# A change to a kernel

A Trainium2 kernel in raw Bass. Each change is traced through the code before it is run; then its result is given, and at the end why.

## The inputs

From the reference program:

~~~python
kernel_name = 'mk_prb_d2_jaxref_r4_2d12f4'
~~~

The reference program's inputs, by name, type and shape:

~~~text
L0_attn_x: float32 [1, 2048, 512]
L0_attn_Wqkv: float32 [512, 1536]
L0_attn_bqkv: float32 [1536]
L0_attn_Wo: float32 [512, 512]
L0_attn_bo: float32 [512]
L0_ffn_Wg: float32 [2, 512]
L0_ffn_W0a: float32 [1024, 512]
L0_ffn_b0a: float32 [1024]
L0_ffn_W0b: float32 [512, 1024]
L0_ffn_b0b: float32 [512]
L0_ffn_W1a: float32 [1024, 512]
L0_ffn_b1a: float32 [1024]
L0_ffn_W1b: float32 [512, 1024]
L0_ffn_b1b: float32 [512]
L1_attn_log_decay: float32 [16]
L1_attn_Wq: float32 [512, 512]
L1_attn_Wk: float32 [512, 512]
L1_attn_Wv: float32 [512, 512]
L1_attn_Wo: float32 [512, 512]
L1_attn_Wg1: float32 [512, 32]
L1_attn_Wg2: float32 [32, 512]
L1_attn_norm_w: float32 [512]
L1_ffn_w1: float32 [1408, 512]
L1_ffn_w2: float32 [1408, 512]
L1_ffn_w3: float32 [512, 1408]
~~~

## The kernel

This version passes the check below. Parts that the changes do not touch are left out, as marked.

~~~python
from contextlib import ExitStack
import numpy as np
import concourse.bass as bass
from concourse import mybir
F32 = mybir.dt.float32
F32R = mybir.dt.float32r
BF16 = mybir.dt.bfloat16
ALU = mybir.AluOpType
ACT = mybir.ActivationFunctionType
AX = mybir.AxisListType
P = 128
T = 2048
D = 512
KT = D // P
CH = 512
NCH = T // CH
NH = 16
HD = D // NH
HPG = P // HD
TT = CH // P
QT = T // P
FH = 1024
FT = FH // P
GH = 1408
GT = GH // P
LN_EPS = 1e-5
NEG = -1e30
class Stage:
# ... lines 29 to 36 left out
    def sb(self, name, shape, dt=F32):
        return self.stack.enter_context(self.nc.sbuf_tensor(f"{self.name}_{name}", shape, dt))
    def ps(self, name, shape):
        return self.stack.enter_context(self.nc.psum_tensor(f"{self.name}_{name}", shape, F32))
    def sem(self, name):
        self.sems.append(self.nc.alloc_semaphore(f"{self.name}_{name}"))
# ... lines 43 to 45 left out
class Chain:
    def __init__(self, eng, sem, base):
        self.eng, self.sem, self.base, self.n = eng, sem, base, 0
    def link(self, ins):
        self.n += 1
        ins.then_inc(self.sem, 1)
        self.eng.wait_ge(self.sem, self.base + self.n)
def wait_alone(pool, sem, value, passed):
    pool.wait_ge(sem, value)
    pool.sem_inc(passed, 1)
def chunk_loop(eng):
    with eng.Fori(0, NCH // 2) as r:
        for par in range(2):
# ... lines 59 to 63 left out
class WeightSplit:
    def __init__(self, st, width, pieces, depth=4, stage=None):
# ... lines 66 to 71 left out
    def load(self, eng, j):
        src, hi, lo = self.pieces[j]
        if j >= self.depth:
            eng.wait_ge(self.lo_done, j - self.depth + 1)
        eng.dma_start(self.stage[j % self.depth][:, 0:src.shape[-1]], src).then_inc(self.loaded[j % self.depth], 16)
# ... lines 77 to 79 left out
    def hi(self, act, j):
        src, hi, lo = self.pieces[j]
        act.wait_ge(self.loaded[j % self.depth], 16 * (j // self.depth + 1))
        act.activation(hi, self.stage[j % self.depth][:, 0:src.shape[-1]], ACT.Copy).then_inc(self.hi_done, 1)
    def hi_all(self, act):
        for j in range(len(self.pieces)):
            self.hi(act, j)
    def lo(self, eng, j):
        src, hi, lo = self.pieces[j]
        eng.wait_ge(self.hi_done, j + 1)
# ... lines 90 to 96 left out
class Quantizer:
    WIDTH = GH // 2
    PIECES = D * GH // P // WIDTH
    def __init__(self, st, weights):
# ... lines 101 to 106 left out
        self.summed, self.moved, self.thr_set = st.sem("q_summed"), st.sem("q_moved"), st.sem("q_thr_set")
        self.cut, self.made, self.stored = st.sem("q_cut"), st.sem("q_made"), st.sem("q_stored")
    def run(self, pool):
        pieces = [0, 0]
        adds = [0]
        def step(ins):
            ins.then_inc(self.summed, 1)
            adds[0] += 1
            pool.wait_ge(self.summed, adds[0])
# ... lines 116 to 126 left out
        def load(src, k):
            pool.dma_start(self.raw[k % 2][:], pieces_of(src)[k]).then_inc(self.loaded[k % 2], 16)
            pieces[k % 2] += 1
        for j, (w_d, q_d, sums_d) in enumerate(self.weights):
# ... lines 131 to 157 left out
            for k in range(self.PIECES):
# ... lines 159 to 167 left out
                if n:
                    pool.wait_ge(self.stored, n * 16)
                pool.tensor_tensor(self.out[:], self.above[:], self.below[:], ALU.subtract).then_inc(self.made, 1)
                pool.wait_ge(self.made, n + 1)
                pool.dma_start(pieces_of(q_d)[k], self.out[:].bitcast(F32)).then_inc(self.stored, 16)
                if k + 2 < self.PIECES:
                    load(w_d, k + 2)
        pool.wait_ge(self.stored, len(self.weights) * self.PIECES * 16)
# ... lines 176 to 184 left out
    chain.link(dve.scalar_tensor_tensor(out=tmp, in0=var, scalar=eps, in1=tmp, op0=ALU.add, op1=ALU.mult))
# ... lines 186 to 191 left out
def normed_qkv_stage(nc, w_d, bqk_d, bv_d, x_d, xh_d, xl_d, qh_d, ql_d, kh_d, kl_d, v_d, alibi):
    NQK, NP = 2 * KT, 2 * KT + TT
    MEAN_AT, CENTER_AT, SQUARE_AT, VAR_AT, ROOT_AT, NORM_AT, LOW_AT = 0, 1, 1, 5, 5, 6, 9
    with Stage(nc, "qkv") as st:
        wh, wl = st.sb("wh", [P, KT, 3 * D], F32R), st.sb("wl", [P, KT, 3 * D], F32R)
        ws = WeightSplit(st, 3 * D, [(w_d[k * P:(k + 1) * P, :], wh[:, k, :], wl[:, k, :]) for k in range(KT)])
# ... lines 198 to 206 left out
        hi, lo = st.sb("hi", [P, 4, CH], F32R), st.sb("lo", [P, 4, CH], F32R)
# ... lines 208 to 223 left out
        LINKS = 5
        @block.sync
        def _(sp):
# ... lines 227 to 235 left out
            for c in range(NCH):
                sp.wait_ge(xl_ready, c + 1)
                for dst, src in ((xh_d, xh), (xl_d, xl)):
                    sp.dma_start(tok(feat(dst), c), src[c % 2][:].bitcast(F32)).then_inc(xn_stored[c % 2], 16)
                if c + 2 < NCH:
                    load_x(c + 2)
                for m in range(NQK):
                    sp.wait_ge(lo_ready, c * NQK + m + 1)
                    f = slice(m % KT * P, (m % KT + 1) * P)
                    for dst, src in ((qh_d, hi), (ql_d, lo)) if m < KT else ((kh_d, hi), (kl_d, lo)):
                        sp.dma_start(dst[f, c * CH:(c + 1) * CH], src[:, m % 4, :].bitcast(F32)
                                     ).then_inc(qk_stored[m % 4], 16)
                sp.wait_ge(taken, (c + 1) * NP)
                sp.dma_start(v_d[c * CH:(c + 1) * CH, :].rearrange("(t p) d -> p t d", p=P), vb[:]).then_inc(v_stored, 16)
# ... lines 250 to 253 left out
        def _(pe):
# ... lines 255 to 263 left out
            ws.wait(pe)
            for c in range(NCH):
                pe.wait_ge(xl_ready, c + 1)
                for m in range(NP):
# ... lines 268 to 270 left out
                    for k in range(KT):
                        edge = (k == 0, k == KT - 1)
                        if m < NQK:
                            s = slice(m * P, (m + 1) * P)
                            last = three_passes(pe, acc[:, m % 4, :], wh[:, k, s], wl[:, k, s],
                                                xh[c % 2][:, k, :], xl[c % 2][:, k, :], *edge)
                        else:
                            s = slice((m - NQK) * P, (m - NQK + 1) * P)
# ... lines 279 to 286 left out
        def _(act):
# ... lines 288 to 297 left out
            def xn_high(c):
# ... lines 299 to 302 left out
                act.activation(xh[c % 2][:], xc[:], ACT.Copy).then_inc(xh_ready, 1)
            act.wait_ge(ones_set, 2)
            square(0)
            ws.hi(act, 0)
            take_root(0)
            ws.hi(act, 1)
            xn_high(0)
            ws.hi(act, 2)
            ws.hi(act, 3)
            for c in range(NCH):
                for m in range(NQK):
# ... lines 314 to 317 left out
                    act.activation(hi[:, m % 4, :], full[:, m % 4, :], ACT.Copy).then_inc(hi_ready, 1)
# ... lines 319 to 326 left out
        def _(dve):
# ... lines 328 to 333 left out
            def normalize(c):
                dve.wait_ge(root_ready, c + 1)
                chain = Chain(dve, newton, c * LINKS)
                rsqrt_newton(dve, chain, inv[:], tmp[:], root[:], var[:, c % 2, :], LN_EPS)
                assert chain.n == LINKS
# ... lines 339 to 344 left out
            def low(n):
                dve.wait_ge(hi_ready, n + 1)
                dve.tensor_tensor(lo[:, n % 4, :], full[:, n % 4, :], hi[:, n % 4, :].bitcast(F32),
# ... lines 348 to 353 left out
            ws.lo(dve, 2)
            ws.lo(dve, 3)
            dve.wait_ge(b_in, 32)
            for c in range(NCH):
                for m in range(NP):
                    dve.wait_ge(made, c * NP + m + 1)
                    if m < NQK:
# ... lines 361 to 363 left out
                        dve.tensor_scalar(full[:, m % 4, :], acc[:, m % 4, :], bqk[:, m:m + 1],
                                          float(HD) ** -0.5 if m < KT else 1.0,
# ... lines 366 to 375 left out
                    if c + 1 < NCH:
                        if m == CENTER_AT:
                            center(c + 1)
                        if m == NORM_AT:
                            normalize(c + 1)
                        if m == LOW_AT:
                            xn_low(c + 1)
        @block.gpsimd
        def _(pool):
            def fold_x(c):
                pool.wait_ge(x_in[c % 2], (c // 2 + 1) * 16)
                if c:
                    pool.wait_ge(var_ready, c)
                fold_tiles(pool, fold, x[c % 2], folded, 2 * c)
            def fold_squares(c):
                pool.wait_ge(squared, c + 1)
                pool.wait_ge(mean_ready, c + 1)
                fold_tiles(pool, fold, sq, folded, 2 * c + 1)
            fold_x(0)
            fold_squares(0)
            ws.lo(pool, 0)
            ws.lo(pool, 1)
            for c in range(1, NCH):
                fold_x(c)
                fold_squares(c)
                for j, (src, dst) in list(enumerate(alibi))[c - 1:c]:
                    rows = rounded[0:src.shape[0], :]
                    pool.dma_start(rows.bitcast(F32), src).then_inc(al_in, 16)
                    pool.wait_ge(al_in, 16 * j + 16)
                    pool.tensor_copy(rows, rows.bitcast(F32)).then_inc(al_rounded, 1)
                    pool.wait_ge(al_rounded, j + 1)
                    pool.dma_start(dst, rows.bitcast(F32)).then_inc(al_stored, 16)
                    pool.wait_ge(al_stored, 16 * j + 16)
QROWS, SROWS, KROWS = 3 * HD, 3 * HD + 4, 3 * HD + 6
# ... lines 410 to 425 stand in the diff
        ident = st.sb("ident", [P, P], BF16)
# ... lines 427 to 439 stand in the diff
        outp = st.ps("outp", [P, 2, CH])
        cst_in, cst_ready = st.sem("cst_in"), st.sem("cst_ready")
        pair_in = [st.sem(f"pair_in{i}") for i in range(2)]
        v_in, row_in = ([st.sem(f"{n}{i}") for i in range(2)] for n in ("v_in", "row_in"))
        unit_made, unit_taken = st.sem("unit_made"), st.sem("unit_taken")
        max_step, rows_made, rows_ready = st.sem("max_step"), st.sem("rows_made"), st.sem("rows_ready")
# ... lines 446 to 647 stand in the diff
                ws.load(pool, j)
                if j:
                    ws.lo(pool, j - 1)
            ws.lo(pool, len(ahead) - 1)
            quantizer.run(pool)
def attention_constants():
    i, j = np.arange(P)[:, None], np.arange(P)[None, :]
    cst = np.stack([np.eye(P), np.where(j > i, NEG, 0.0), np.where(i > j, NEG, 0.0)], axis=1).astype(np.float32)
    slope = np.float32([1.0 / 2 ** (h / 2) for h in range(NH)])
    hi = (slope.view(np.uint32) & np.uint32(0xFFFFF000)).view(np.float32)
    lo = slope - hi
    pos = np.arange(T, dtype=np.float32)
    one = np.ones(T, np.float32)
    q = np.stack([np.stack([-pos, hi[h] * one, -pos, lo[h] * one]) for h in range(NH)])
    k = np.stack([np.stack([hi[h] * one, pos, lo[h] * one, pos, one, one]) for h in range(NH)])
    return cst, q.reshape(NH * 4, T), k.reshape(NH * 6, T)
class ExpertWeights:
    def __init__(self, st, wa_d, wb_d, wo_d=None):
        self.wah, self.wal = st.sb("wah", [P, KT, FH], F32R), st.sb("wal", [P, KT, FH], F32R)
        self.wbh, self.wbl = st.sb("wbh", [P, FT, D], F32R), st.sb("wbl", [P, FT, D], F32R)
        self.pieces = [(wa_d[k * P:(k + 1) * P, :], self.wah[:, k, :], self.wal[:, k, :]) for k in range(KT)]
        self.pieces += [(wb_d[f * P:(f + 1) * P, :], self.wbh[:, f, :], self.wbl[:, f, :]) for f in range(FT)]
        if wo_d is not None:
            self.woh, self.wol = st.sb("woh", [P, KT, D], F32R), st.sb("wol", [P, KT, D], F32R)
            self.pieces += [(wo_d[k * P:(k + 1) * P, :], self.woh[:, k, :], self.wol[:, k, :]) for k in range(KT)]
def expert_stage(nc, name, expert, act_fn, w, split, wg_d, bias_d, xh_d, xl_d, resid_d, out_d,
                 att_d=None, sum_d=None, inv_d=None, zh_d=None, zl_d=None):
    proj, norm = att_d is not None, zh_d is not None
    wah, wal, wbh, wbl = w.wah, w.wal, w.wbh, w.wbl
    MEAN_AT, CENTER_AT, SQUARE_AT, VAR_AT, ROOT_AT, INVERT_AT = 1, 2, 3, 3, 5, 5
    BIAS_AT, RESID_AT, SPLIT_AT = 3, 4, 6
    with Stage(nc, name) as st:
        if proj:
            woh, wol = w.woh, w.wol
# ... lines 682 to 684 left out
            sums = st.sb("sums", [P, NH * T // P])
            sum_in, inverted, inv_out = st.sem("sum_in"), st.sem("inverted"), st.sem("inv_out")
            inv_in, at_normed = st.sem("inv_in"), st.sem("at_normed")
            by_rows = [d.rearrange("h (a b) -> (h a) b", b=NH * T // P) for d in (sum_d, inv_d)]
        if split:
            ws = WeightSplit(st, FH, w.pieces)
        if norm:
# ... lines 692 to 701 left out
            LINKS = 5
# ... lines 703 to 724 left out
        stored, y_free = st.sem("stored"), st.sem("y_free")
        passed = st.sem("passed")
        block = st.block()
        LEAD = 2 * FT
        def scale(eng, c):
            eng.wait_ge(newton, (c + 1) * LINKS)
            eng.wait_ge(squared, c + 1)
            eng.tensor_tensor(yc[:], yc[:], rinv[:].rearrange("p (a t) -> p a t", a=1).to_broadcast([P, KT, CH]),
                              ALU.mult).then_inc(normed, 1)
        def z_low(eng, c):
            eng.wait_ge(zh_ready, c + 1)
            eng.tensor_tensor(zl[:], yc[:], zh[:].bitcast(F32), ALU.subtract).then_inc(zl_ready, 1)
        def chunks(eng):
            return ((c // 2, c % 2, c) for c in range(NCH)) if norm else chunk_loop(eng)
        @block.sync
        def _(sp):
            if proj:
                sp.dma_start(sums[:], by_rows[0]).then_inc(sum_in, 16)
            sp.dma_start(wg[:], wg_d).then_inc(s_in, 16)
            sp.dma_start(bias[:], bias_d).then_inc(s_in, 16)
            if split:
                for j in range(KT):
                    ws.load(sp, j)
            for r, par, c in chunks(sp):
# ... lines 749 to 751 left out
                if split and c == 0:
                    for j in range(KT, len(w.pieces)):
                        ws.load(sp, j)
                if proj:
                    sp.wait_ge(at_lo, c + 1)
                    sp.dma_start(at[par][:], tok(feat(att_d), c)).then_inc(at_in[par], 16)
                    sp.wait_ge(inv_out, 16)
                    sp.wait_ge(at_normed, c + 1)
                    for h in range(NH):
                        s = slice(h % HPG * HD, (h % HPG + 1) * HD)
                        sp.dma_start(inv[s, h // HPG, :], inv_d[h:h + 1, bass.ds(c * CH, CH)].to_broadcast([HD, CH])
# ... lines 763 to 766 left out
        def _(pe):
# ... lines 768 to 773 left out
            pe.sem_inc(downed, LEAD)
            if proj:
                pe.sem_inc(at_used, 1)
# ... lines 777 to 779 left out
            if split:
                ws.wait(pe, KT)
            for r, par, c in chunks(pe):
                def up_product(f):
                    pe.wait_ge(activated, c * FT + f + 1)
                    for k in range(KT):
                        s = slice(f * P, (f + 1) * P)
# ... lines 787 to 789 left out
                def down_product(f):
                    if split:
                        ws.wait(pe, KT + f + 1)
                    pe.wait_ge(lo_ready, c * FT + f + 3)
                    for m in range(KT):
                        s = slice(m * P, (m + 1) * P)
# ... lines 796 to 827 left out
        def _(act):
# ... lines 829 to 834 left out
            def z_high(c):
# ... lines 836 to 838 left out
                act.activation(zh[:], yc[:], ACT.Copy).then_inc(zh_ready, 1)
            act.sem_inc(activated, 2)
            if proj:
                act.sem_inc(stored, 16)
                act.wait_ge(inverted, 1)
                act.dma_start(by_rows[1], sums[:]).then_inc(inv_out, 16)
# ... lines 845 to 849 left out
            for r, par, c in chunks(act):
                def high(f):
                    act.wait_ge(hmasked, c * FT + f + 3)
                    act.wait_ge(downed, c * FT + f - 1 + LEAD)
                    act.activation(hh[:, f % 2, :], masked[:, f % 2, :], ACT.Copy).then_inc(hi_ready, 1)
                for f in range(FT):
# ... lines 856 to 862 left out
                    if proj and f == SPLIT_AT:
                        act.wait_ge(at_normed, c + 2)
                        act.wait_ge(at_used, c + 1)
                        act.activation(ath[:], at[par][:], ACT.Copy).then_inc(at_hi, 1)
# ... lines 867 to 872 left out
                if proj:
                    act.wait_ge(added, c + 2)
                    act.dma_start(tok(feat(out_d), c), y[:]).then_inc(stored, 16)
# ... lines 876 to 880 left out
        def _(dve):
# ... lines 882 to 887 left out
            def invert(c):
# ... lines 889 to 891 left out
                chain = Chain(dve, newton, c * LINKS)
# ... lines 893 to 897 left out
            dve.sem_inc(masks, 1)
            dve.sem_inc(hmasked, 2)
            dve.sem_inc(lo_ready, 2)
            dve.sem_inc(added, 1)
            dve.sem_inc(resided, 1)
# ... lines 903 to 905 left out
            if proj:
                dve.sem_inc(at_lo, 2)
                dve.wait_ge(sum_in, 16)
                dve.reciprocal(sums[:], sums[:]).then_inc(inverted, 1)
# ... lines 910 to 917 left out
            for r, par, c in chunks(dve):
# ... lines 919 to 927 left out
                for f in range(FT):
# ... lines 929 to 937 left out
                    if f == BIAS_AT:
                        if proj:
                            dve.wait_ge(stored, c * 16 + 16)
# ... lines 941 to 951 left out
                    if norm and c and f == INVERT_AT:
                        chain = invert(c - 1)
# ... lines 954 to 956 left out
                dve.wait_ge(downed, c * FT + FT + LEAD)
# ... lines 958 to 967 left out
        def _(pool):
# ... lines 969 to 984 left out
            pool.sem_inc(biased, KT)
            if proj:
                pool.sem_inc(at_normed, 1)
                for r, par, c in chunks(pool):
                    wait_alone(pool, at_in[par], r * 16 + 16, passed)
                    wait_alone(pool, inv_in, (c + 1) * NH * 16, passed)
                    pool.tensor_tensor(at[par][:], at[par][:], inv[:], ALU.mult).then_inc(at_normed, 1)
                pool.wait_ge(stored, NCH * 16 + 16)
                return
            pool.sem_inc(y_free, 1)
            if split:
                ws.lo_all(pool)
            for r, par, c in chunks(pool):
# ... lines 998 to 1003 left out
                pool.dma_start(tok(feat(out_d), c), y[:]).then_inc(stored, 16)
                pool.wait_ge(stored, c * 16 + 16)
                if norm and c:
                    pool.wait_ge(z_stored, c * 32)
                pool.sem_inc(y_free, 1)
# ... lines 1009 to 1012 left out
def glu_stage(nc, w1_d, w2_d, w3_d, xh_d, xl_d, resid_d, out_d):
    LOAD = 3
    with Stage(nc, "glu") as st:
# ... lines 1016 to 1030 left out
        added, y_ready, stored, y_free = st.sem("added"), st.sem("y_ready"), st.sem("stored"), st.sem("y_free")
        passed = st.sem("passed")
        block = st.block()
        LEAD = 2 * GT
        def load_weights(eng, i):
            fs = slice(loads[i][0] * P, (loads[i][-1] + 1) * P)
            for w, w_d in ((w1, w1_d), (w2, w2_d)):
                eng.dma_start(w[:, :, fs].bitcast(F32), w_d[:, fs].rearrange("(k p) n -> p k n", p=P)).then_inc(up_in[i], 16)
# ... lines 1039 to 1041 left out
        def _(sp):
# ... lines 1043 to 1050 left out
        def _(pe):
            pe.sem_inc(downed, LEAD)
# ... lines 1053 to 1081 left out
        def _(act):
# ... lines 1083 to 1085 left out
            for r, par, c in chunk_loop(act):
                def high(f):
                    n = par * GT + f
                    act.wait_ge(hid_ready, c * GT + f + 3)
                    act.wait_ge(downed, c * GT + f - 1 + LEAD)
                    act.activation(hh[:, n % 2, :], hid[:, n % 2, :], ACT.Copy).then_inc(hi_ready, 1)
# ... lines 1092 to 1098 left out
        def _(dve):
            dve.sem_inc(hid_ready, 2)
            dve.sem_inc(lo_ready, 2)
            dve.sem_inc(added, 1)
            dve.sem_inc(y_ready, 1)
            for r, par, c in chunk_loop(dve):
# ... lines 1105 to 1117 left out
                dve.wait_ge(downed, c * GT + GT + LEAD)
                dve.tensor_tensor(y[:], resid[:], down[:], ALU.add).then_inc(added, 1)
                dve.wait_ge(added, c + 2)
                dve.sem_inc(y_ready, 1)
        @block.gpsimd
        def _(pool):
            pool.sem_inc(y_free, 1)
            for r, par, c in chunk_loop(pool):
                wait_alone(pool, added, c + 2, passed)
                pool.dma_start(tok(feat(out_d), c), y[:]).then_inc(stored, 16)
                pool.wait_ge(stored, c * 16 + 16)
                pool.sem_inc(y_free, 1)
# ... lines 1130 to 1151 left out
def lightning_stage(nc, cst_d, w_d, wg1_d, wg2_d, decay_p_d, decay_f_d, norm_w_d, xh_d, xl_d, resid_d, out_d):
    with Stage(nc, "lin") as st:
        NC = 4 * P + HD + KT * P + P + 1
        cst = st.sb("cst", [P, NC])
        at = np.cumsum([0, P, P, P, P, HD, KT * P, P, 1])
        dist, causal, cpos, diag, msel, spread, ident, kpos = (cst[:, a:b] for a, b in zip(at[:-1], at[1:]))
# ... lines 1158 to 1171 left out
        kt_, kd = st.sb("kt", [P, KT, CH]), st.sb("kd", [P, KT, TT, P])
# ... lines 1173 to 1183 left out
        ws = WeightSplit(st, D, [p for n in order for p in pieces[n]],
# ... lines 1185 to 1197 left out
        stored = st.sem("stored")
        block = st.block()
        LINKS = 5
# ... lines 1201 to 1203 left out
        def wait_taken(eng, kind, c, n=0):
            e, count = rg.taken(kind, c, n)
            eng.wait_ge(taken[e], count)
        def arrived(eng, kind, c, n=0):
            eng.wait_ge(made, rg.made(kind, c, n))
            return bank(kind, c, n)
        @block.sync
        def _(sp):
            for dst, src in ((cst, cst_d), (ld_p, decay_p_d), (ld_f, decay_f_d), (nw, norm_w_d)):
                sp.dma_start(dst[:], src).then_inc(s_in, 16)
# ... lines 1214 to 1216 left out
            sp.dma_start(g2[0:HD, :], wg2_d).then_inc(g2_in, 16)
            for c in range(NCH):
# ... lines 1219 to 1222 left out
                if c == 0:
                    for j in range(KT, len(ws.pieces)):
                        ws.load(sp, j)
                    ws.wait(sp)
                else:
                    wait_taken(sp, "out", c - 1, KT - 1)
                    sp.dma_start(tok(feat(out_d), c - 1), y[:]).then_inc(stored, 16)
                    sp.wait_ge(stored, c * 16)
                sp.dma_start(y[:], tok(feat(resid_d), c)).then_inc(r_in, 16)
            wait_taken(sp, "out", NCH - 1, KT - 1)
            sp.dma_start(tok(feat(out_d), NCH - 1), y[:]).then_inc(stored, 16)
            sp.wait_ge(stored, NCH * 16)
        @block.tensor
        def _(pe):
# ... lines 1237 to 1262 left out
            def output(c):
                ws.wait(pe)
# ... lines 1265 to 1271 left out
            def score(c, i):
                t, g = divmod(i, KT)
                pe.wait_ge(qblk_ready, c * NI + i + 1)
                pe.matmul(slot("score", c, i), kt_[:, g, t * P:(t + 1) * P],
                          qblk[:, t % 2, g].rearrange("p h c -> p (h c)"), start=True, stop=True).then_inc(made, 1)
            def attend(c, i):
# ... lines 1278 to 1281 left out
                wait_taken(pe, "score", c, i)
                if i == 0:
# ... lines 1284 to 1287 left out
                    wait_taken(pe, "v", c, TT - 1)
# ... lines 1289 to 1294 left out
                if t == 0:
                    wait_taken(pe, "turn", c, g)
# ... lines 1297 to 1303 left out
            for c in range(NCH):
                pe.wait_ge(x_in, c * 32 + 32)
                ws.wait(pe, KT)
# ... lines 1307 to 1310 left out
                ws.wait(pe, 2 * KT)
# ... lines 1312 to 1315 left out
                ws.wait(pe, 3 * KT)
# ... lines 1317 to 1321 left out
                ws.wait(pe, 4 * KT)
# ... lines 1323 to 1346 left out
        def _(act):
            def take(dst, fn, kind, c, n=0):
                act.activation(dst, arrived(act, kind, c, n), fn).then_inc(taken["act"], 1)
# ... lines 1350 to 1355 left out
            def high(c):
                if c:
                    act.wait_ge(made, rg.made("out", c - 1, KT - 1))
                for g in range(KT):
                    act.wait_ge(normed, c * KT + g + 1)
                    act.activation(ogh[:, g, :], og[:, g, :], ACT.Copy).then_inc(hi_ready, 1)
            def split(names):
# ... lines 1363 to 1407 left out
        def _(dve):
# ... lines 1409 to 1412 left out
            def invert(c):
# ... lines 1414 to 1416 left out
                chain = Chain(dve, newton, c * LINKS)
# ... lines 1418 to 1439 left out
                dve.tensor_tensor(dec[:, i % 3], arrived(dve, "score", c, i).rearrange("p (h c) -> p h c", c=P),
                                  pair_decay[:, g * HPG:(g + 1) * HPG, :], ALU.mult).then_inc(taken["dve"], 1)
# ... lines 1442 to 1482 left out
                    dve.tensor_tensor(kd[:, g, :, :], arrived(dve, "turn", c, g).rearrange("p (t f) -> p t f", f=P),
                                      k_decay[:, g * P:(g + 1) * P].rearrange("p (a f) -> p a f", a=1).to_broadcast([P, TT, P]),
                                      ALU.mult).then_inc(taken["dve"], 1)
# ... lines 1486 to 1496 left out
        def _(pool):
# ... lines 1498 to 1524 left out
def build(nc, i, out):
# ... lines 1526 to 1529 left out
    v_d, att_d = dram("v", [T, D]), dram("att", [D, T])
    sum_d, inv_d = dram("softmax_sums", [NH, T]), dram("softmax_inverses", [NH, T])
# ... lines 1532 to 1534 left out
    aq_d, ak_d = dram("alibi_q_rounded", [NH * 4, T]), dram("alibi_k_rounded", [NH * 6, T])
# ... lines 1536 to 1583 left out
~~~

## The check

Each version is built for the chip and then run in the instruction-level simulator with its race detector on. The run must end, and the outputs must be finite and agree with the reference within bounds. A version can fail by a data race, a semaphore race, a deadlock, NaN or inf, wrong values, a read of memory that it has not written, or a refusal by the build. The simulator fills memory that was never written with NaN and refuses most reads of bytes that still belong to an earlier tile.

## Change 1, to the kernel above

~~~diff
--- before.py
+++ after.py
@@ -410,16 +410,17 @@
 MAIN = [(c, kt) for c in range(NCH) for kt in range(TT * (c + 1))]
 UNITS = [(t, g) for t in range(QT) for g in range(t // TT + 1)]
 NS = len(MAIN)
-FIRST_UNIT_STEP, LAST_UNIT_STEP = 9, 34
-UNITS_AT = [[u for u in range(NS) if FIRST_UNIT_STEP + u * (LAST_UNIT_STEP - FIRST_UNIT_STEP) // NS == s]
-            for s in range(NS)]
-ROW_STEP = LAST_UNIT_STEP + 1
+NPAIR = NH // 2
+CHUNK_END = [sum(TT * (b + 1) for b in range(c + 1)) for c in range(NCH)]
+LEAD, TURN_AFTER = 21, 2
 def main_span(c, kt):
     off = max(kt - TT * c, 0) * P
     return off, min(off, CH - 2 * P)
 def unit_span(t, g):
     width = CH if g < t // TT else (t % TT + 1) * P
     return width, max(width, 2 * P)
+def last_unit_of(n):
+    return n // NCH * NS + CHUNK_END[n % NCH] - 1
 def attention_stage(nc, cst_d, aq_d, ak_d, qh_d, ql_d, kh_d, kl_d, v_d, att_d, sum_d, ahead, ternary):
     with Stage(nc, "att") as st:
         cst = st.sb("cst", [P, 3, P])
@@ -427,13 +428,13 @@
         neg_q, neg_k = st.sb("neg_q", [P, P], BF16), st.sb("neg_k", [P, P], BF16)
         qs = [[st.sb(f"qs{i}{h}", [KROWS, T], F32R) for h in range(2)] for i in range(2)]
         ks = [[st.sb(f"ks{i}{h}", [KROWS, T], F32R) for h in range(2)] for i in range(2)]
-        vs = [st.sb(f"vs{i}", [P, QT, 2, 2 * HD]) for i in range(2)]
+        vs = [st.sb(f"vs{i}", [P, QT, 4 * HD]) for i in range(2)]
         probs = st.sb("probs", [P, 4, 2, CH])
         maxes = st.sb("maxes", [P, 2, QT, NCH])
-        negmax = st.sb("negmax", [P, 2, QT])
+        negmax = st.sb("negmax", [P, 2, TT])
         turned = st.sb("turned", [P, P])
-        split = turned[:, 0:2 * 2 * QT].rearrange("p (a h t) -> p a h t", a=2, h=2)
-        rows = st.sb("rows", [2 * 2 * QT, P], F32R)
+        split = turned[:, 0:2 * 2 * TT].rearrange("p (a h t) -> p a h t", a=2, h=2)
+        rows = [st.sb(f"rows{i}", [2 * 2 * TT, P], F32R) for i in range(2)]
         att = st.sb("att", [P, 2, CH])
         scores = st.ps("scores", [P, 2, 2, CH])
         unit = st.ps("unit", [P, 2, CH])
@@ -446,202 +447,232 @@
         scored, exped, summed = st.sem("scored"), st.sem("exped"), st.sem("summed")
         copied, stored = st.sem("copied"), [st.sem(f"stored{i}") for i in range(2)]
         block = st.block()
-        NPAIR = NH // 2
         LOADS = 2 * (2 * (3 + 1) + 3 + 1)
-        MAX_LINKS = NCH + 2
+        MAX_LINKS = 3
+        NG, NN = NPAIR * NS, NPAIR * NCH
         ws = WeightSplit(st, FH, ahead, 2)
         quantizer = Quantizer(st, ternary)
-        def pairs(eng, body):
-            with eng.Fori(0, NPAIR // 2 - 1) as r:
-                for par in range(2):
-                    body(r * 2 + par, par, r, True)
-            body(NPAIR - 2, 0, NPAIR // 2 - 1, True)
-            body(NPAIR - 1, 1, NPAIR // 2 - 1, False)
+        def v_cols(h):
+            return slice(h * 2 * HD, (h + 1) * 2 * HD)
+        def turns_before(v):
+            done = [n for n in range(NN) if last_unit_of(n) + TURN_AFTER <= v]
+            return done, [n for n in done if last_unit_of(n) + TURN_AFTER == v]
         @block.sync
         def _(sp):
             sp.dma_start(cst[:], cst_d).then_inc(cst_in, 16)
-            def load_queries(p, par, t):
+            def load_queries(p, t):
+                par = p % 2
                 for h in range(2):
-                    f, sem, q = bass.ds(p * 2 * HD + h * HD, HD), pair_in[par], qs[par][h]
+                    f, q = slice((p * 2 + h) * HD, (p * 2 + h + 1) * HD), qs[par][h]
                     for b, q_d in enumerate((qh_d, ql_d, qh_d)):
-                        sp.dma_start(q[b * HD:(b + 1) * HD, t].bitcast(F32), q_d[f, t]).then_inc(sem, 16)
-                    sp.dma_start(q[QROWS:SROWS, t].bitcast(F32), aq_d[bass.ds(p * 8 + h * 4, 4), t]).then_inc(sem, 16)
-            def load_keys(p, par):
+                        sp.dma_start(q[b * HD:(b + 1) * HD, t].bitcast(F32), q_d[f, t]).then_inc(pair_in[par], 16)
+                    sp.dma_start(q[QROWS:SROWS, t].bitcast(F32), aq_d[(p * 2 + h) * 4:(p * 2 + h + 1) * 4, t]
+                                 ).then_inc(pair_in[par], 16)
+            def load_keys(p):
+                par = p % 2
                 for h in range(2):
-                    f, sem, k = bass.ds(p * 2 * HD + h * HD, HD), pair_in[par], ks[par][h]
+                    f, k = slice((p * 2 + h) * HD, (p * 2 + h + 1) * HD), ks[par][h]
                     for b, k_d in enumerate((kh_d, kh_d, kl_d)):
-                        sp.dma_start(k[b * HD:(b + 1) * HD, :].bitcast(F32), k_d[f, :]).then_inc(sem, 16)
-                    sp.dma_start(k[QROWS:KROWS, :].bitcast(F32), ak_d[bass.ds(p * 12 + h * 6, 6), :]).then_inc(sem, 16)
+                        sp.dma_start(k[b * HD:(b + 1) * HD, :].bitcast(F32), k_d[f, :]).then_inc(pair_in[par], 16)
+                    sp.dma_start(k[QROWS:KROWS, :].bitcast(F32), ak_d[(p * 2 + h) * 6:(p * 2 + h + 1) * 6, :]
+                                 ).then_inc(pair_in[par], 16)
+            def load_values(p):
+                sp.dma_start(vs[p % 2][:, :, HD:3 * HD], v_d[:, p * 2 * HD:(p + 1) * 2 * HD].rearrange(
+                    "(t p) d -> p t d", p=P)).then_inc(v_in[p % 2], 16)
+            early, late = slice(0, T - CH), slice(T - CH, T)
+            def store(p, c):
+                n = p * NCH + c
+                sp.wait_ge(copied, n + 1)
                 for h in range(2):
-                    sp.dma_start(vs[par][:, :, h, 0:HD], v_d[:, bass.ds(p * 2 * HD + h * HD, HD)].rearrange(
-                        "(t p) d -> p t d", p=P)).then_inc(v_in[par], 16)
-            early, late = slice(0, T - CH), slice(T - CH, T)
-            def load(p, par):
-                load_queries(p, par, early)
-                load_queries(p, par, late)
-                load_keys(p, par)
-            def store(p, c):
-                sp.wait_ge(copied, p * NCH + c + 3)
-                for h in range(2):
-                    o = h * 2 * HD
-                    sp.dma_start(att_d[bass.ds((p * 2 + h) * HD, HD), c * CH:(c + 1) * CH], att[o:o + HD, c % 2, :]
+                    o, s = (HD, 0) if h == 0 else (2 * HD, 3 * HD)
+                    sp.dma_start(att_d[(p * 2 + h) * HD:(p * 2 + h + 1) * HD, c * CH:(c + 1) * CH],
+                                 att[o:o + HD, c % 2, :]).then_inc(stored[c % 2], 16)
+                    sp.dma_start(sum_d[p * 2 + h:p * 2 + h + 1, c * CH:(c + 1) * CH], att[s:s + 1, c % 2, :]
                                  ).then_inc(stored[c % 2], 16)
-                    sp.dma_start(sum_d[bass.ds(p * 2 + h, 1), c * CH:(c + 1) * CH], att[o + HD:o + HD + 1, c % 2, :]
-                                 ).then_inc(stored[c % 2], 16)
-            def max_rows(p, par, r):
-                sp.wait_ge(rows_ready, p + 1)
+            def max_rows(n):
+                p, c = divmod(n, NCH)
+                sp.wait_ge(rows_ready, n + 1)
                 for h in range(2):
                     for part in range(2):
-                        src = rows[(part * 2 + h) * QT:(part * 2 + h + 1) * QT, :]
-                        dst = qs[par][h][SROWS + part:SROWS + part + 1, :].rearrange("a (t q) -> a t q", q=P)
-                        sp.dma_start(dst.bitcast(F32), src.bitcast(F32)).then_inc(row_in[par], 16)
-            load(0, 0)
-            max_rows(0, 0, 0)
-            load(1, 1)
-            def body(p, par, r, more):
-                again = not isinstance(p, int) or p + 2 < NPAIR
-                for c in range(NCH - 2):
-                    store(p, c)
-                if again:
+                        r = (part * 2 + h) * TT
+                        dst = qs[p % 2][h][SROWS + part:SROWS + part + 1, c * CH:(c + 1) * CH]
+                        sp.dma_start(dst.bitcast(F32).rearrange("a (t q) -> a t q", q=P),
+                                     rows[n % 2][r:r + TT, :].bitcast(F32)).then_inc(row_in[n % 2], 16)
+            def refill_late(p):
+                sp.wait_ge(summed, (p + 1) * NS)
+                load_queries(p + 2, late)
+                load_keys(p + 2)
+                load_values(p + 2)
+            for p in range(2):
+                load_queries(p, early)
+                load_queries(p, late)
+                load_keys(p)
+                load_values(p)
+                if p == 0:
+                    max_rows(0)
+                    max_rows(1)
+            for p in range(NPAIR):
+                if p:
+                    store(p - 1, NCH - 1)
+                    if p + 1 < NPAIR:
+                        refill_late(p - 1)
+                max_rows(p * NCH + 2)
+                store(p, 0)
+                store(p, 1)
+                max_rows(p * NCH + 3)
+                if p + 2 < NPAIR:
                     sp.wait_ge(scored, p * NS + NS - QT)
-                    load_queries(p + 2, par, early)
-                store(p, NCH - 2)
-                if more:
-                    max_rows(p + 1, 1 - par, r)
-                if again:
-                    sp.wait_ge(summed, (p + 1) * NS + 4)
-                    load_queries(p + 2, par, late)
-                    load_keys(p + 2, par)
-                store(p, NCH - 1)
-            pairs(sp, body)
+                    load_queries(p + 2, early)
+                if p + 1 < NPAIR:
+                    max_rows((p + 1) * NCH)
+                store(p, 2)
+                if p + 1 < NPAIR:
+                    max_rows((p + 1) * NCH + 1)
+            store(NPAIR - 1, NCH - 1)
         @block.tensor
         def _(pe):
-            def unit_product(p, par, u, heads=(0, 1)):
-                t, g = UNITS[u]
+            def unit_product(v, h):
+                p, (t, g) = v // NS, UNITS[v % NS]
+                par = p % 2
                 width, cover = unit_span(t, g)
-                for h in heads:
-                    pe.wait_ge(unit_taken, (p * NS + u) * 2 + h + 1)
-                    diag = g == t // TT
-                    last = pe.matmul(unit[:, h, 0:cover], qs[par][h][0:SROWS, t * P:(t + 1) * P],
-                                     ks[par][h][0:SROWS, g * CH:g * CH + cover], start=True, stop=not diag)
+                if v % NS == 0 and h == 0:
+                    pe.wait_ge(pair_in[par], (p // 2 + 1) * LOADS * 16)
+                if v:
+                    pe.wait_ge(unit_taken, 2 * v + h - 1)
+                diag = g == t // TT
+                last = pe.matmul(unit[:, h, 0:cover], qs[par][h][0:SROWS, t * P:(t + 1) * P],
+                                 ks[par][h][0:SROWS, g * CH:g * CH + cover], start=True, stop=not diag)
+                if diag:
+                    last = pe.matmul(unit[:, h, width - P:width], ident[:], neg_q[:], start=False, stop=True)
+                last.then_inc(unit_made, 1)
+            def turn(n, v):
+                pe.wait_ge(max_step, (n + 1) * MAX_LINKS)
+                if v:
+                    pe.wait_ge(unit_taken, 2 * v - 1)
+                pe.transpose(unit[:, 0, 0:P], turned[:], cst[:, 0, :]).then_inc(rows_made, 1)
+            def turned_before(v):
+                done, now = turns_before(v)
+                if now:
+                    pe.wait_ge(rows_ready, len(done))
+            def score(g):
+                p, (c, kt) = g // NS, MAIN[g % NS]
+                par, n = p % 2, p * NCH + c
+                off, start = main_span(c, kt)
+                if kt == 0:
+                    pe.wait_ge(row_in[n % 2], (n // 2 + 1) * 64)
+                if g % NS == 0:
+                    pe.wait_ge(v_in[par], (p // 2 + 1) * 16)
+                if g >= 2:
+                    pe.wait_ge(exped, g - 1)
+                for h in range(2):
+                    diag = kt >= TT * c
+                    last = pe.matmul(scores[:, g % 2, h, start:CH], ks[par][h][:, kt * P:(kt + 1) * P],
+                                     qs[par][h][:, c * CH + start:(c + 1) * CH], start=True, stop=not diag)
                     if diag:
-                        last = pe.matmul(unit[:, h, width - P:width], ident[:], neg_q[:], start=False, stop=True)
-                    last.then_inc(unit_made, 1)
-            def turn(p):
-                pe.wait_ge(max_step, (p + 1) * MAX_LINKS)
-                pe.wait_ge(unit_taken, (p + 1) * NS * 2 + 2)
-                pe.transpose(unit[:, 0, 0:P], turned[:], cst[:, 0, :]).then_inc(rows_made, 1)
-            def sums(p, par, s):
-                c, kt = MAIN[s]
+                        last = pe.matmul(scores[:, g % 2, h, off:off + P], ident[:], neg_k[:],
+                                         start=False, stop=True)
+                last.then_inc(scored, 1)
+            def sums(g):
+                p, (c, kt) = g // NS, MAIN[g % NS]
+                n = p * NCH + c
                 off, _ = main_span(c, kt)
-                pe.wait_ge(exped, p * NS + s + 3)
-                if kt == 0:
-                    pe.wait_ge(copied, p * NCH + c + 1)
+                pe.wait_ge(exped, g + 1)
+                if kt == 0 and n >= 2:
+                    pe.wait_ge(copied, n - 1)
                 for h in range(2):
-                    last = pe.matmul(outp[h * 2 * HD:(h + 1) * 2 * HD, c % 2, off:CH], vs[par][:, kt, h, :],
-                                     probs[:, s % 4, h, off:CH], start=kt == 0, stop=kt == TT * (c + 1) - 1,
+                    last = pe.matmul(outp[v_cols(h), c % 2, off:CH], vs[p % 2][:, kt, v_cols(h)],
+                                     probs[:, g % 4, h, off:CH], start=kt == 0, stop=kt == TT * (c + 1) - 1,
                                      skip_group_check=True)
                 last.then_inc(summed, 1)
-            def body(p, par, r, more):
-                for s, (c, kt) in enumerate(MAIN):
-                    off, start = main_span(c, kt)
-                    if s == 0:
-                        pe.wait_ge(row_in[par], r * 64 + 64)
-                        pe.wait_ge(v_in[par], r * 32 + 32)
-                    pe.wait_ge(exped, p * NS + s + 1)
-                    for h in range(2):
-                        diag = kt >= TT * c
-                        last = pe.matmul(scores[:, s % 2, h, start:CH], ks[par][h][:, kt * P:(kt + 1) * P],
-                                         qs[par][h][:, c * CH + start:(c + 1) * CH], start=True, stop=not diag)
-                        if diag:
-                            last = pe.matmul(scores[:, s % 2, h, off:off + P], ident[:], neg_k[:],
-                                             start=False, stop=True)
-                    last.then_inc(scored, 1)
-                    if more:
-                        if s == FIRST_UNIT_STEP:
-                            pe.wait_ge(pair_in[1 - par], (r + par) * LOADS * 16 + LOADS * 16)
-                        for u in UNITS_AT[s][:1]:
-                            unit_product(p + 1, 1 - par, u)
-                    if s > 1:
-                        sums(p, par, s - 2)
-                    if more:
-                        for u in UNITS_AT[s][1:]:
-                            unit_product(p + 1, 1 - par, u)
-                        if s == ROW_STEP:
-                            turn(p + 1)
-                sums(p, par, NS - 2)
-                sums(p, par, NS - 1)
-            pe.sem_inc(summed, 4)
             pe.wait_ge(cst_ready, 6)
-            pe.wait_ge(pair_in[0], LOADS * 16)
-            for u in range(NS):
-                unit_product(0, 0, u)
-            turn(0)
-            pairs(pe, body)
+            for v in range(LEAD):
+                _, now = turns_before(v)
+                for n in now:
+                    turn(n, v)
+                turned_before(v)
+                for h in range(2):
+                    unit_product(v, h)
+            for g in range(NG):
+                v = g + LEAD
+                now = turns_before(v)[1]
+                score(g)
+                for n in now:
+                    turn(n, v)
+                if v < NG and not now:
+                    unit_product(v, 0)
+                if g > 1:
+                    sums(g - 2)
+                if v < NG:
+                    if now:
+                        turned_before(v)
+                        unit_product(v, 0)
+                    unit_product(v, 1)
+            sums(NG - 2)
+            sums(NG - 1)
         @block.scalar
         def _(act):
-            act.sem_inc(exped, 2)
-            act.sem_inc(copied, 2)
+            def copy_out(p, c):
+                n = p * NCH + c
+                act.wait_ge(summed, p * NS + CHUNK_END[c])
+                if n >= 2:
+                    act.wait_ge(stored[c % 2], n // 2 * 64)
+                act.activation(att[:, c % 2, :], outp[:, c % 2, :], ACT.Copy).then_inc(copied, 1)
+            FIRST = 6
+            for j in range(FIRST):
+                ws.hi(act, j)
+            for g in range(NG):
+                p, (c, kt) = g // NS, MAIN[g % NS]
+                off, _ = main_span(c, kt)
+                act.wait_ge(scored, g + 1)
+                if g >= 4:
+                    act.wait_ge(summed, g - 3)
+                act.activation(probs[:, g % 4, :, off:CH], scores[:, g % 2, :, off:CH], ACT.Exp).then_inc(exped, 1)
+                if kt == 2 and g > 2:
+                    copy_out((g - 3) // NS, MAIN[(g - 3) % NS][0])
+                if g + FIRST < len(ahead):
+                    ws.hi(act, g + FIRST)
+            copy_out(NPAIR - 1, NCH - 1)
             for i in range(2):
-                act.sem_inc(stored[i], 4 * 16)
-            ws.hi_all(act)
-            def copy_out(p, c):
-                act.wait_ge(summed, p * NS + len([1 for m in MAIN if m[0] <= c]) + 4)
-                act.wait_ge(stored[c % 2], (p * (NCH // 2) + c // 2) * 4 * 16 + 4 * 16)
-                act.activation(att[:, c % 2, :], outp[:, c % 2, :], ACT.Copy).then_inc(copied, 1)
-            def body(p, par, r, more):
-                for s, (c, kt) in enumerate(MAIN):
-                    off, _ = main_span(c, kt)
-                    act.wait_ge(scored, p * NS + s + 1)
-                    act.wait_ge(summed, p * NS + s + 1)
-                    act.activation(probs[:, s % 4, :, off:CH], scores[:, s % 2, :, off:CH], ACT.Exp).then_inc(exped, 1)
-                    if kt == 2 and c > 0:
-                        copy_out(p, c - 1)
-                copy_out(p, NCH - 1)
-            pairs(act, body)
-            for i in range(2):
-                act.wait_ge(stored[i], (NPAIR * NCH // 2 + 1) * 4 * 16)
+                act.wait_ge(stored[i], NN // 2 * 64)
         @block.vector
         def _(dve):
-            def take(p, u):
-                t, g = UNITS[u]
+            def take(v):
+                t, g = UNITS[v % NS]
                 width, _ = unit_span(t, g)
                 for h in range(2):
-                    dve.wait_ge(unit_made, (p * NS + u) * 2 + h + 1)
+                    dve.wait_ge(unit_made, 2 * v + h + 1)
                     dve.tensor_reduce(maxes[:, h, t, g:g + 1], unit[:, h, 0:width], AX.X, ALU.max).then_inc(unit_taken, 1)
-            def finish_max(p):
-                dve.wait_ge(unit_taken, (p + 1) * NS * 2 + 2)
-                dve.wait_ge(rows_made, p + 1)
-                chain = Chain(dve, max_step, p * MAX_LINKS)
-                for g in range(NCH):
-                    t = slice(g * TT, (g + 1) * TT)
-                    chain.link(dve.tensor_reduce(negmax[:, :, t], maxes[:, :, t, 0:g + 1], AX.X, ALU.max, negate=True))
+            def finish_max(n):
+                c = n % NCH
+                dve.wait_ge(unit_taken, 2 * (last_unit_of(n) + 1))
+                if n:
+                    dve.wait_ge(rows_made, n)
+                chain = Chain(dve, max_step, n * MAX_LINKS)
+                chain.link(dve.tensor_reduce(negmax[:], maxes[:, :, c * TT:(c + 1) * TT, 0:c + 1], AX.X, ALU.max, negate=True))
                 chain.link(dve.tensor_copy(split[:, 0].bitcast(F32R), negmax[:]))
                 chain.link(dve.tensor_tensor(split[:, 1].bitcast(F32R), negmax[:], split[:, 0], ALU.subtract))
                 assert chain.n == MAX_LINKS
-                dve.wait_ge(rows_made, p + 2)
-                dve.tensor_copy(rows[:], unit[0:2 * 2 * QT, 0, 0:P]).then_inc(rows_ready, 1)
-            def body(p, par, r, more):
-                for s, (c, kt) in enumerate(MAIN):
-                    if more:
-                        for u in UNITS_AT[s]:
-                            take(p + 1, u)
-                        if s == ROW_STEP - 1:
-                            finish_max(p + 1)
-            dve.sem_inc(unit_taken, 2)
-            dve.sem_inc(rows_made, 1)
+            def take_rows(n):
+                dve.wait_ge(rows_made, n + 1)
+                if n >= 2:
+                    dve.wait_ge(row_in[n % 2], n // 2 * 64)
+                dve.tensor_copy(rows[n % 2][:], unit[0:2 * 2 * TT, 0, 0:P]).then_inc(rows_ready, 1)
             dve.wait_ge(cst_in, 16)
             dve.tensor_copy(ident[:], cst[:, 0, :]).then_inc(cst_ready, 1)
             dve.tensor_copy(neg_q[:], cst[:, 1, :]).then_inc(cst_ready, 1)
             dve.tensor_copy(neg_k[:], cst[:, 2, :]).then_inc(cst_ready, 1)
             dve.memset(turned[:], 0.0).then_inc(cst_ready, 1)
             for i in range(2):
-                dve.memset(vs[i][:, :, :, HD:], 1.0).then_inc(cst_ready, 1)
+                dve.memset(vs[i][:].rearrange("p t (a b) -> p t a b", b=HD)[:, :, 0:4:3, :], 1.0).then_inc(cst_ready, 1)
             dve.wait_ge(cst_ready, 6)
-            for u in range(NS):
-                take(0, u)
-            finish_max(0)
-            pairs(dve, body)
+            for v in range(NG + TURN_AFTER):
+                for n in turns_before(v)[1]:
+                    take_rows(n)
+                if v < NG:
+                    take(v)
+                for n in range(NN):
+                    if last_unit_of(n) == v:
+                        finish_max(n)
         @block.gpsimd
         def _(pool):
             for j in range(len(ahead)):
~~~

### Trace

1. The hunks in order.
 - Constants: `FIRST_UNIT_STEP`, `UNITS_AT` and `ROW_STEP` go. `NPAIR`, `CHUNK_END`, `LEAD = 21`, `TURN_AFTER = 2` and `last_unit_of` come in.
 - SBUF: `vs` becomes [P, 16, 128], `negmax` [P, 2, 4], `split` 16 columns of `turned`, and `rows` two tiles of [16, P].
 - SP: pairs are unrolled. Loads, stores, `max_rows(n)` per chunk and `refill_late` touch `pair_in`, `v_in`, `row_in`, `stored`.
 - PE: `unit_product(v, h)`, `turn(n, v)`, `score(g)` and `sums(g)` run over flat indices, touching `unit`, `scores`, `outp`.
 - ACT: `copy_out` moves to kt == 2 of the next chunk, and `ws.hi` is interleaved.
 - DVE: `finish_max(n)` and `take_rows(n)` run per chunk. The initial `sem_inc` credits on `unit_taken`, `rows_made`, `exped`, `copied`, `summed` and `stored` go.

2. Constants by hand. NS = 4 + 8 + 12 + 16 = 40 and `CHUNK_END` = [4, 12, 24, 40]. UNITS has the same 40 entries, four times c+1 per chunk. NG = 8·40 = 320 and NN = 32. `last_unit_of` gives 3, 11, 23, 39, then 43, 51 and so on; for n = 31 it is 7·40 + 39 = 319. Turn points lie two later: 5, 13, 25, 41, 45, ..., 321. No two coincide.

3. The `vs` layout. The memset view `[:, :, 0:4:3, :]` picks blocks 0 and 3, columns 0-31 and 96-127. The load fills `HD:3 * HD`, columns 32-95. Head 0 uses columns 0-63, so its sums land at partition 0 and its values at 32. Head 1 uses 64-127, with values at 64 and sums at 96. `o, s = (HD, 0) if h == 0 else (2 * HD, 3 * HD)` matches, and every byte has a writer before PE's waits on `cst_ready` 6 and `v_in`.

4. The `rows` layout. `split` places a·8 + h·4 + t in columns 0-15; the transpose puts these on partitions 0-15. `r = (part * 2 + h) * TT` reads the same order. Rewriting `rows[n % 2]` waits `row_in[n % 2]` at n//2·64, which is four DMAs of 16 per earlier use. That is consistent.

5. Do `scores`, `probs` and `outp` remain protected without the credits? `score(g)` waits `exped` g-1, so exp g-2 is finished before its banks are rewritten. Exp g waits `summed` g-3, so sums g-4 is finished before `probs[:, g % 4]` is rewritten. `sums` at kt == 0 waits `copied` n-1, so copy n-2 has freed the bank. The two heads write partitions 0-63 and 64-127, which are different quadrants; the Trainium skill's PSUM page says `first_mm` clears only the quadrants written. Closed.

6. Copy-out trips. At g = 6 (chunk 1, kt 2), g-3 = 3 names chunk 0 and the wait is `summed` 4. PE issues `sums(3)` at g = 5, after `score(5)`, and exp 6 needs only `summed` 3. The next `sums(4)` has n = 1 and needs no copy. At g = 42, `copy_out(0, 3)` waits `summed` 40, issued at g = 41. No cycle appears there.

7. Refills. One pair has 8 early query DMAs, 8 late and 8 key DMAs: 24, equal to `LOADS`. Early queries of pair p+2 wait `scored` p·40 + 24, which covers chunks 0-2. Unit v = p·40 + 39 is issued at g = p·40 + 18, ahead of that matmul, and the tensor-engine page gives MATMULs program order. The late part waits `summed` (p+1)·40. Both precede unit 80 at g = 59. Closed.

8. Unit banks, first trips. `take(v)` increments `unit_taken` twice, so after v-1 the h = 0 read stands at 2v-1 and the h = 1 read at 2v. `unit_product(v, h)` waits 2v + h - 1: 2v-1 for bank 0 and 2v for bank 1. For v = 5, `turn(0, 5)` waits `max_step` 3 and `unit_taken` 9, which is unit 4's head 0. DVE takes unit 3, runs `finish_max(0)`, takes unit 4, then waits for the turn in `take_rows(0)`. Unit 5's product follows `rows_ready` 1. This closes.

9. A middle trip. At g = 20, v = 41, `turn(3, 41)` waits `max_step` 12 and `unit_taken` 81. DVE has by then taken units 0 to 40, which supply 82. `rows_ready` 4 then lets SP run `max_rows(3)`, before chunk 3 starts at g = 24. Since units 40 and 41 of pair 1 exist, the count is available.

10. Does the last trip also have its count? At g = 300, v = 321, `turns_before(321)[1]` is [31] because 319 + 2 = 321. PE calls `turn(31, 321)`, and its lines are `if v:` and `pe.wait_ge(unit_taken, 2 * v - 1)`. The wait is for 641.

11. Who can supply 641? The only increment of `unit_taken` is in `take`: `.then_inc(unit_taken, 1)` for two heads. DVE's loop is `for v in range(NG + TURN_AFTER)` but `if v < NG: take(v)` limits it to v = 0 to 319. The total is 2·320 = 640. The earlier `dve.sem_inc(unit_taken, 2)` is among the removed lines. The whole block after the left-out parts stands in the diff, so no other increment of it exists there.

12. Does PE certainly get to that wait? `for g in range(NG)` includes g = 300, and `turn` is called for every n in `now` with no `v < NG` test; that test guards only the unit products. PE is in order at its waits, so `score(301)` and all later sums stop.

13. Consequences on the others. DVE at v = 321 executes `take_rows(31)`, which waits `rows_made` 32; only 31 transposes are done. SP reaches `max_rows(31)` in `max_rows((p + 1) * NCH + 1)`-style order later, in p = 7's iteration, and waits `rows_ready` 32. ACT waits `scored` 302. None of these increments `unit_taken`, so nothing releases PE.

14. Could something fail before g = 300? `finish_max(n)` waits `rows_made` n before rewriting `turned`, and `take_rows` is ordered against the next bank 0 product by `turned_before`. Weight splitting, with FIRST = 6 and depth 2, alternates pool loads, ACT `hi` and pool `lo`; ACT finishing six pieces first only needs pool, which does not wait on attention in those lines. No earlier unordered pair is found.

15. Weighing. The layout and bank recycling hold for units 0 to 319. The final turn's wait for 641 on a semaphore that ends at 640 is certain on every schedule, so the forecast is a hang in the attention stage at g = 300.

Verdict before the run: it deadlocks (chance of passing: 2 in 100).

### Result

The version deadlocked.

~~~text
DeadlockException: Deadlock detected!
simulate(): machine quiescent with 42 timeline(s) still parked — deadlock:
  core 0 I-1855: parked on SemWait { wait: SyncWait { sync_type: semaphore, id: 112, ant_name: Some("att_rows_ready"), wait_mode: sem_ge_imm, wait_value: Some(32), wait_reg: None }, receive_overhead_ns: 0 }
  core 0 I-5645: parked on SemWait { wait: SyncWait { sync_type: semaphore, id: 109, ant_name: Some("att_unit_taken"), wait_mode: sem_ge_imm, wait_value: Some(641), wait_reg: None }, receive_overhead_ns: 29 }
~~~

## Trying a fix

Steps 10 and 11 found it: the message's `att_unit_taken` wait for 641 is `turn(31, 321)`, against 640 increments; the `att_rows_ready` wait for 32 is SP's `max_rows(31)` behind it. The turn needs only the last existing unit's head 0 read, count 639.

~~~diff
--- before.py
+++ after.py
@@ -549,5 +549,5 @@
                 pe.wait_ge(max_step, (n + 1) * MAX_LINKS)
                 if v:
-                    pe.wait_ge(unit_taken, 2 * v - 1)
+                    pe.wait_ge(unit_taken, 2 * min(v, NG) - 1)
                 pe.transpose(unit[:, 0, 0:P], turned[:], cst[:, 0, :]).then_inc(rows_made, 1)
             def turned_before(v):
~~~

Turn 31 now waits for 639, the read of bank 0 by unit 319, and `max_step` 96 already follows all 640 reads. Earlier turns keep their counts. DVE reaches `take_rows(31)` at v = 321, so `rows_ready` 32 arrives, and SP fills chunk 31's rows before `score(304)`. The remaining risk is in what has not yet run: the tail from g = 301, the later stages and the comparison of values. Chance of passing: 88 in 100.

The patched version passed the check.

The run confirms that this wait was the one fault the check stops on: with it capped, the stage runs to its end and the outputs agree with the reference (not run on a chip). The patch cures the fault and gives up no overlap or part of the change. Another place is the guard `if v:`, which could skip the wait for v above `NG`, since `finish_max` has by then waited for every unit read.

## Why change 1 failed

The rule comes from the code: a wait above a semaphore's total is never met. A chip would hang too; the Trainium skill's page on debugging hangs lists an unsatisfiable set of semaphore waits as a cause. In the earlier kernel `turn` waited for `(p + 1) * NS * 2 + 2`, exactly the units of the pairs so far plus the credit, so the total always covered it.

The trace in hindsight. Steps 10 and 11 decided it, by setting the last turn's wait against what the guarded loop supplies.

Step 1 is false in saying that `copy_out` moves to kt == 2 of the next chunk: for chunks 0 to 2 it already stood there, and only the copy of the last chunk of pairs 0 to 6 moves. The last pair's stays after the loop.

Step 12 is false in "that test guards only the unit products": under `if v < NG`, `turned_before(v)` is guarded as well. The conclusion holds, since `turn` itself is unguarded.

Step 13 is false in placing `max_rows(31)` at "`max_rows((p + 1) * NCH + 1)`-style order": for p = 7 it is `max_rows(p * NCH + 3)`, 28 + 3 = 31.

Step 14 rested partly on left-out lines of `WeightSplit`. The patched version, which differs only in this wait, passed, so those lines hold no other fault that the check reports.

To carry over. When a wait's count is computed from a loop index, work out the largest count it asks for and compare it with all that the semaphore can receive: the increments of the producer's loop under its guards, plus any initial credit that is still there. Trailing trips that run past the last produced unit are one place where the two part.
